# A change to a kernel

A Trainium2 kernel in raw Bass. Each change is traced through the code before it is run; then its result is given, and at the end why.

## The inputs

From the reference program:

~~~python
kernel_name = 'mk_adj_resnorm_d2_adj_r2_55b89d'
~~~

The reference program's inputs, by name, type and shape:

~~~text
x: float32 [8, 1024, 384]
adj: float32 [8, 1024, 1024]
L0_gnn_wq: float32 [384, 384]
L0_gnn_bq: float32 [384]
L0_gnn_wk: float32 [384, 384]
L0_gnn_bk: float32 [384]
L0_gnn_wv: float32 [384, 384]
L0_gnn_bv: float32 [384]
L0_gnn_wo: float32 [384, 384]
L0_gnn_bo: float32 [384]
L0_gnn_w1: float32 [384, 1536]
L0_gnn_b1: float32 [1536]
L0_gnn_w2: float32 [1536, 384]
L0_gnn_b2: float32 [384]
L0_gnn_alpha1: float32 [384]
L0_gnn_gamma1: float32 [384]
L0_gnn_alpha2: float32 [384]
L0_gnn_gamma2: float32 [384]
L1_gnn_Wq: float32 [384, 384]
L1_gnn_bq: float32 [384]
L1_gnn_Wk: float32 [384, 384]
L1_gnn_bk: float32 [384]
L1_gnn_Wv: float32 [384, 384]
L1_gnn_bv: float32 [384]
L1_gnn_beta: float32 []
~~~

## The kernel

This version passes the check below. Parts that the changes do not touch are left out, as marked.

~~~python
from contextlib import ExitStack
import concourse.bass as bass
from concourse import mybir
F32 = mybir.dt.float32
F32R = mybir.dt.float32r
ALU = mybir.AluOpType
ACT = mybir.ActivationFunctionType
P = 128
B, N, D = 8, 1024, 384
FF = 1536
QT = N // P
KT = D // P
CH = 512
NC = N // CH
TPC = CH // P
FT = FF // P
HEADS = (8, 12)
HD = (D // HEADS[0], D // HEADS[1])
GROUP = (2, 4)
VCOL = (64, 32)
RMS_EPS, LN_EPS = 1e-6, 1e-5
MASKED = -9e15
BIG = 3.0e38
STEPS = [QT * h for h in HEADS]
STEP0 = [0, STEPS[0]]
NSTEP = sum(STEPS)
GROUPS = [STEPS[l] // GROUP[l] for l in (0, 1)]
GROUP0 = [0, GROUPS[0]]
NGROUP = sum(GROUPS)
QK = 2 * KT
UNITS = ([("x", k, 0) for k in range(KT)] + [("qk", u, 0) for u in range(2)] + [("v", t, 0) for t in range(2)]
# ... lines 32 to 34 left out
PROJ = len(UNITS)
SPLIT = PROJ - QT
VLATE = PROJ - TPC
LATE = (4, 3)
PE_LATE = ({-3: (0, 1), -1: (2, 3)}, {-3: (1,), -2: (2, 3)})
DVE_LATE = ({-2: (0, 1), -1: (2,), 0: (3,)}, {-3: (1,), -2: (2, 3)})
TR = 2 * NC * KT
HU = NC * FT
LAST = 4
HIDDEN_AHEAD = 3
YS = HU - LAST - 1
ROOTS = 4 * QT
AHEAD = 3
TS = AHEAD + 1
PV_PARTS = (1, 2)
PTS = 8
AS = 2
ADJ_USES = QT // AS
STAT_LAG, LN_LAG = 1, 3
def done(kind, i, c):
    return UNITS.index((kind, i, c)) + 1
def splits_through(n):
    return sum(kind != "v" for kind, _, _ in UNITS[0:n + 1])
def bank_of(l, n):
    if n >= VLATE - 2 * l:
        return (7, 4, 5, 6, 4, 7)[n - VLATE + 2] if l == 1 else (6, 4, 5, 7)[n - VLATE]
    return ((7, 4, 5, 6, 0, 1, 2, 3) if l == 1 else (2, 3, 0, 1, 4, 5, 6, 7))[n % 8]
def last_in_bank(l, n, bank):
    return max((m for m in range(n) if bank_of(l, m) == bank), default=None)
def head_tile(h):
    return h // (P // HD[1])
EXTRA = HEADS[0] - 2
TAIL = 64 - HD[0]
def pair_col(is_k, part, pair):
    return ((2 * is_k + part) * HEADS[0] // 2 + pair) * N
def stack_col(is_k, h):
    return (is_k * HEADS[1] + h) * N
STACK_ROWS = (((0, 0), (1, 32)), ((0, 0), (1, 64)))
SHIFTED_TO = (64, 32)
HELPED = (5, 12)
COPIES = ([(u, 1, (0, 1)) for u in range(QK)],
          [(u, c, (part,)) for c in range(NC) for part in range(2) for u in range(2)]
          + [(u, 1, (part,)) for u in range(2, QK) for part in range(2)])
BIASES = 2 * 4 + 2 + 2
def halved(layer, m):
    return layer == 1 and m == 0
# ... lines 81 to 93 left out
def stack_sem(layer, m, is_k):
    return 2 if (layer, m, is_k) == (1, KT - 1, 1) else is_k
def staged(layer, m, s, queue):
    tiles = [(l, i) for l in range(layer + 1) for i in range(KT if l < layer else m + 1)]
    return 16 * sum(d[-1] == queue for l, i in tiles for w in range(2) if stack_sem(l, i, w) == s
                    for d in stack_dmas(l, i, w))
def gnn_kernel(nc, x, adj, wq0, bq0, wk0, bk0, wv0, bv0, wo, bo, w1, b1, w2, b2, al1, ga1, al2, ga2,
               wq1, bq1, wk1, bk1, wv1, bv1, beta, out):
    with ExitStack() as ctx:
        def sb(name, shape, dt=F32, at=ctx):
            return at.enter_context(nc.sbuf_tensor(name, shape, dt))
        def sem(name):
            return ctx.enter_context(nc.semaphore(name))
        def dram(name, shape):
            return nc.dram_tensor(name, shape, F32, kind="Internal").ap()
# ... lines 109 to 112 left out
        X = sb("X", [P, QT, D])
        O = sb("O", [P, QT, D])
        V = sb("V", [P, QT, D])
# ... lines 116 to 122 left out
        ident = sb("ident", [P, P])
        nmax = sb("nmax", [P, QT, HEADS[1]])
        rsum = sb("rsum", [P, QT, HEADS[1]])
        OT = sb("OT", [P, 2, P])
# ... lines 127 to 139 left out
        PT = sb("PT", [P, PTS, QT, P], at=attn)
        T = sb("T", [P, TS, N], at=attn)
        sb("below_wqk", [P, P + P], at=attn)
        maskt = sb("maskt", [P, N], at=attn)
        A = sb("A", [P, AS, N], at=attn)
# ... lines 145 to 153 left out
        ps = ctx.enter_context(nc.psum_tensor("ps", [P, 8, CH], F32))
        def f32(ap):
            return ap.bitcast(F32)
# ... lines 157 to 168 left out
        wqk_in = [sem(f"wqk_in{i}") for i in range(4)]
        wv_in = sem("wv_in")
        proj_ready = sem("proj_ready")
        proj_hi = sem("proj_hi")
        proj_done = sem("proj_done")
        stacked = [[sem(f"stacked_{w}_{e}") for w in ("q", "k", "last")] for e in ("sync", "gpsimd")]
        shifted = [sem("shifted_q"), sem("shifted_k")]
        adj_in = [sem(f"adj_in{i}") for i in range(AS)]
        mask_step = sem("mask_step")
        mask_ready = sem("mask_ready")
        scores_ready = sem("scores_ready")
        sum_ready = sem("sum_ready")
        exp_ready = sem("exp_ready")
        pt_ready = sem("pt_ready")
        pt_evacA = sem("pt_evacA")
        pt_evacB = [sem("pt_evacB_vector"), sem("pt_evacB_scalar")]
        pv_ready = sem("pv_ready")
        ot_evac = sem("ot_evac")
        ob_ready = sem("ob_ready")
        recip_ready = sem("recip_ready")
        norm_done = sem("norm_done")
        wo_in = sem("wo_in")
        ff_in = [sem(f"ff_in{f}") for f in range(FT)]
        tr_ready = sem("tr_ready")
        tr_hi = sem("tr_hi")
        tr_lo = sem("tr_lo")
        ao_ready = sem("ao_ready")
        xbo_ready = sem("xbo_ready")
        res_ready = sem("res_ready")
        sq_ready = sem("sq_ready")
        x1_ready = sem("x1_ready")
        dve_step = sem("dve_step")
        rms_ready = sem("rms_ready")
        stats_step = sem("stats_step")
        waits_passed = sem("waits_passed")
        var_ready = sem("var_ready")
        ln_ready = sem("ln_ready")
# ... lines 206 to 219 left out
        def rows(w):
            return w.rearrange("(k p) n -> p k n", p=P)
        PIECES = []
# ... lines 223 to 232 left out
            PIECES.append((rows(w2)[:, i * KT:(i + 1) * KT, :], None, [d_ff[f][:, half:2 * half] for f in fs], "tiles"))
        NP_ = len(PIECES)
        PW = 2 * KT * D
        def split_view(i, part):
            s = arena[:, (i % 3) * PW:(i % 3 + 1) * PW]
            kind = PIECES[i][3]
            if kind != "rows" and kind != "tiles":
                return s.rearrange("p (m h k c) -> p h k m c", m=KT, h=2, k=KT)[:, part]
            if kind == "rows":
                return s.rearrange("p (h k n) -> p h k n", h=2, k=KT)[:, part]
            return s.rearrange("p (f h n) -> p h f n", f=KT, h=2)[:, part]
        def raw_view(i):
            v = raw[i % 3]
            if PIECES[i][3] == "cols":
                return v.rearrange("p (k m c) -> p k m c", k=KT, m=KT)
            return v.rearrange("p (k n) -> p k n", k=KT)
        def split_parts(i, part):
            dst, src = split_view(i, part), raw_view(i)
            if PIECES[i][3] != "pairs":
                return [(dst, src)]
            heads = raw[i % 3].rearrange("p (k n) -> p k n", k=KT)
            out_ = []
            for a in range(2):
                pair = heads[:, :, 0:EXTRA * HD[0]].rearrange("p k (m a c) -> p a k m c", a=2, c=HD[0])[:, a]
                tail = heads[:, :, (EXTRA + a) * HD[0]:(EXTRA + a + 1) * HD[0]].rearrange("p k (m c) -> p k m c", c=TAIL)
                out_.append((dst[:, :, :, 64 * a:64 * a + HD[0]], pair))
                out_.append((dst[:, :, :, 64 * a + HD[0]:64 * (a + 1)], tail))
            return out_
        def all_split(q):
            return 16 * sum(piece_outs(j) for j in range(q, NP_, 3))
        def piece_outs(i):
            return len(PIECES[i][2])
        def outs_before(i):
            return sum(piece_outs(j) for j in range(i % 3, i + 1, 3))
        def stack(is_k, h):
            c = stack_col(is_k, h)
            return arena[0:96, c:c + N]
        def half_rows(is_k, part, h):
            r, c = 64 * (h % 2), pair_col(is_k, part, h // 2)
            return arena[r:r + HD[0], c:c + N]
        def v_cols(layer, h):
            return slice(h * HD[layer], (h + 1) * HD[layer])
        def last_of_group(layer, s):
            return s < STEPS[layer] and s % GROUP[layer] == GROUP[layer] - 1
        def wait_alone(eng, sem_, value):
            eng.wait_ge(sem_, value)
            eng.sem_inc(waits_passed, 1)
        def unit_weights(sp, l, u):
            sp.dma_start(f32(wqk[:, u % 4, :]), d_qk[l, u // 2, u % 2]).then_inc(wqk_in[u % 4], 16)
        def first_weights(sp, l, units):
            for u in units:
                if u < 2:
                    unit_weights(sp, l, u)
            sp.dma_start(f32(wv[:]).rearrange("p h k n -> p (h k n)"), d_v[l]).then_inc(wv_in, 16)
            for u in units:
                if u >= 2:
                    unit_weights(sp, l, u)
        def store_and_next(sp, b, t):
            sp.wait_ge(x_free, b * QT + t + 1)
            nb = (b + 1) % B
            sp.dma_start(X[:, t, :], x[nb, t * P:(t + 1) * P, :]).then_inc(x_in[t], 16)
            sp.wait_ge(out_ready, b * QT + t + 1)
            sp.dma_start(out[b, t * P:(t + 1) * P, :], O[:, t, :]).then_inc(out_done[t], 16)
        def copy_stacks(eng, b, l, u, chunk, parts, mine):
# ... lines 297 to 301 left out
            else:
                wait_alone(eng, proj_done, b * 2 * PROJ + l * PROJ + n)
            for row, n, part, col, at, c, queue in stack_dmas(l, m, is_k):
                if queue == mine and part in parts and (c == chunk or not halved(l, m)):
                    eng.dma_start(f32(arena[at:at + n, col + cols.start:col + cols.stop]),
                                  f32(staging(l, u, part)[row:row + n, cols])
                                  ).then_inc(stacked[queue][stack_sem(l, m, is_k)], 16)
        def shift_unit(copy, u):
            is_k, at = u % 2, SHIFTED_TO[u % 2]
            for j in range(P // HD[1]):
                col = stack_col(is_k, u // 2 * (P // HD[1]) + j)
                mm = copy(arena[at:at + HD[1], col:col + N], f32(staging(1, u, 0)[j * HD[1]:(j + 1) * HD[1], :]))
            mm.then_inc(shifted[is_k], 1)
        def wait_stacks(eng, b, l, m, is_k):
            for s in (is_k,) if stack_sem(l, m, is_k) == is_k else (is_k, 2):
                for queue in range(2):
                    eng.wait_ge(stacked[queue][s], b * staged(1, KT - 1, s, queue) + staged(l, m, s, queue))
        def o_space(i):
            return O[:].rearrange("p t n -> p (t n)")[:, i * N:(i + 1) * N]
        def staging(l, u, part):
            if l == 0:
                return arena[:, pair_col(u % 2, part, u // 2):pair_col(u % 2, part, u // 2) + N]
            if u != QK - 1:
                return stg[:, u % 2, part, :]
            return o_space(2 * part).bitcast(F32R)
        def adj_rows(l, t):
            return o_space(1) if l == 1 and t == 0 else A[:, (t + 1 - l) % AS, :]
        def t_slot(l, s):
            if l == 0:
                return T0[:, s % TS, :]
            return PT[:, 2 + s, :, :].rearrange("p k q -> p (k q)") if s < 2 else T[:, s % TS, :]
        def pt_slot(i):
            return (i + PTS // 2) % PTS
        def acts_b(l, i):
            return (i % 4 == 1 or i % 12 == 7) if l == 1 else i % 2 == 1
        def t_bank(i, part):
            return 4 + (2 * i + part) % 3
        def evacs_b(l, i, by):
            return sum(acts_b(l, j) == by for j in range(i))
        def wait_evac_b(eng, b, l, i, by):
            count = sum(evacs_b(l_, STEPS[l_], by) for l_ in (0, 1))
            eng.wait_ge(pt_evacB[by], b * count + l * evacs_b(0, STEPS[0], by) + evacs_b(l, i, by))
        def copied_at(l, i):
            G = GROUP[l]
            return i // G - 1 if G < i < STEPS[l] + G and i % G == G - 1 else None
        def scaled_at(l, i):
            return copied_at(l, i - 1)
        def rms(link, b, idx, t, gain):
            nc.vector.wait_ge(rms_ready, b * 2 * QT + idx + 1)
            link(nc.vector.scalar_tensor_tensor(out=O[:, t, :], in0=O[:, t, :], scalar=stat[:, t, 2:3], in1=gain,
                                                op0=ALU.mult, op1=ALU.mult))
        def layer_stats(b, src, idx, t):
            nc.vector.bn_stats(stat[:, t, 4:10], src).then_inc(stats_step, 1)
            wait_alone(nc.vector, stats_step, b * 2 * QT + idx + 1)
            nc.vector.bn_aggr(stat[:, t, 10:12], stat[:, t, 4:10]).then_inc(var_ready, 1)
        def layer_norm(b, src, dst, idx, t):
            nc.vector.wait_ge(ln_ready, b * 2 * QT + idx + 1)
            return nc.vector.tensor_scalar(dst, src, stat[:, t, 10:11], stat[:, t, 12:13], ALU.subtract, ALU.mult)
        def inverse_root(pool, b, n, src, eps, dst):
            nc.gpsimd.tensor_tensor(src, src, eps, ALU.add).then_inc(root_step, 1)
            pool.wait_ge(root_step, b * ROOTS + n)
            return nc.gpsimd.tensor_tensor(dst, src, powc, ALU.pow)
        def lo_tr(dve, b, k):
            c, kt = k % (NC * KT) // KT, k % KT
            dve.wait_ge(tr_hi, b * TR + k + 1)
            dve.tensor_tensor(xT1[:, c, 1, kt, :], ps[:, tr_bank(k), :], f32(xT1[:, c, 0, kt, :]), ALU.subtract
                              ).then_inc(tr_lo, 1)
        def tail_sum(dve, b, t):
            dve.wait_ge(pre2_ready, b * QT + t + 1)
            dve.wait_ge(y_rows, b * QT + t + 1)
            dve.tensor_tensor(O[:, t, :], ps[:, t % TPC, 0:D], O[:, t, :], ALU.add).then_inc(res_ready, 1)
        def tail_norms(dve, b, link, t):
            rms(link, b, QT + t, t, al2_b)
            dve.wait_ge(pool_step, b * QT + t + 1)
            link(dve.tensor_tensor(O[:, t, :], O[:, t, :], X[:, t, :], ALU.add))
            layer_stats(b, O[:, t, :], t, t)
        def tail_end(dve, b, t):
            layer_norm(b, O[:, t, :], X[:, t, :], t, t).then_inc(x_ready, 1)
        def lo_unit(dve, b, l, n):
            kind, i, c = UNITS[n]
            src, sl = ps[:, bank_of(l, n), :], slice(c * CH, (c + 1) * CH)
            if kind == "v":
                dve.wait_ge(proj_ready, b * 2 * PROJ + l * PROJ + n + 1)
                dve.tensor_tensor(V[:, i, :], src[:, 0:D], bvb[:, l, :], ALU.add).then_inc(proj_done, 1)
                return
            splits = sum(kind_ != "v" for kind_, _, _ in UNITS[0:n + 1])
            dve.wait_ge(proj_hi, b * 2 * SPLIT + l * SPLIT + splits)
            if kind == "x":
                dve.tensor_tensor(xT[:, 1, i, sl], src, f32(xT[:, 0, i, sl]), ALU.subtract).then_inc(proj_done, 1)
            else:
                m, is_k = i // 2, i % 2
                if (l, i, c) == (1, QK - 1, 0):
                    dve.wait_ge(mask_ready, b * QT + 1)
                dve.scalar_tensor_tensor(
                    out=staging(l, i, 1)[:, sl], in0=src, scalar=bqk[:, l % 2, is_k, m:m + 1],
                    in1=f32(staging(l, i, 0)[:, sl]), op0=ALU.add, op1=ALU.subtract).then_inc(proj_done, 1)
        def feed_forward(b, link):
            dve = nc.vector
            for k in range(KT, NC * KT):
                lo_tr(dve, b, k)
            def x1(t):
                rms(link, b, t, t, al1_b)
                dve.tensor_tensor(O[:, t, :], O[:, t, :], ga1_b, ALU.add).then_inc(x1_ready, 1)
            for t in range(QT):
                dve.wait_ge(xbo_ready, b * QT + t + 1)
                dve.wait_ge(ao_ready, b * QT + t + 1)
                dve.tensor_tensor(O[:, t, :], ps[:, ao_bank(t), 0:D], X[:, t, :], ALU.add).then_inc(res_ready, 1)
                if t >= 2:
                    x1(t - 2)
# ... lines 411 to 438 left out
        def tr_bank(k):
            if k < NC * KT:
                return k
            return (7, 0, 1)[k % KT] if k < NC * KT + KT else 7
        def ao_bank(t):
            return (6 + t) % 8
        def out_stats(b, t):
            nc.vector.wait_ge(x_free, b * QT + t + 1)
            layer_stats(b, O[:, t, :], QT + t, t)
        def transposed_unit(pe, k):
            c, kt = k % (NC * KT) // KT, k % KT
            for j in range(TPC):
                mm = pe.transpose(ps[:, tr_bank(k), j * P:(j + 1) * P], O[:, c * TPC + j, kt * P:(kt + 1) * P], ident[:])
            mm.then_inc(tr_ready, 1)
        block = ctx.enter_context(nc.Block())
        @block.sync
        def _(sp):
            for t in range(QT):
                sp.dma_start(X[:, t, :], x[0, t * P:(t + 1) * P, :]).then_inc(x_in[t], 16)
            for i in range(NP_ + 2):
# ... lines 459 to 463 left out
                if j >= 0:
                    sp.wait_ge(w_lo, j + 1)
                    s = arena[:, (j % 3) * PW:(j % 3 + 1) * PW].rearrange("p (d n) -> p d n", d=piece_outs(j))
                    for d, dst in enumerate(PIECES[j][2]):
                        sp.dma_start(dst, f32(s[:, d, :])).then_inc(split_out[j % 3], 16)
                if j == NP_ - 4:
                    for q in range(3):
# ... lines 471 to 474 left out
            with nc.Fori(0, B, engines=[sp.engine], hint_back_edge=True) as b:
                for l in (0, 1):
# ... lines 477 to 481 left out
                    for u, c, parts in COPIES[l]:
                        copy_stacks(sp, b, l, u, c, parts, 0)
                        if u + 4 < QK and c == 1 and 1 in parts:
                            sp.wait_ge(proj_ready, b * 2 * PROJ + l * PROJ + done("qk", u, 1))
                            unit_weights(sp, l, u + 4)
                        if u == 3 and 1 in parts:
                            sp.dma_start(adj_rows(l, l), adj[b, l * P:(l + 1) * P, :]).then_inc(adj_in[l], 16)
                    for t in range(1 + l, QT):
                        if t >= AS:
                            sp.wait_ge(sum_ready, b * NSTEP + STEP0[l] + (t - AS + 1) * HEADS[l])
                        sp.dma_start(adj_rows(l, t), adj[b, t * P:(t + 1) * P, :]).then_inc(adj_in[t % AS], 16)
                        if l == 1 and t >= 3:
                            store_and_next(sp, b, t - 3)
                    if l == 0:
                        sp.wait_ge(sum_ready, b * NSTEP + STEPS[0])
                        sp.dma_start(f32(wos[:]).rearrange("p h k n -> p (h k n)"), d_o).then_inc(wo_in, 16)
                        sp.wait_ge(scores_ready, b * NSTEP + STEPS[0])
                        for f in range(FT):
                            w = 2 * half
                            sp.dma_start(f32(arena[:, f * w:(f + 1) * w]), d_ff[f]).then_inc(ff_in[f], 16)
                    else:
                        store_and_next(sp, b, QT - 3)
                        wait_alone(sp, mask_ready, b * QT + QT)
                        wait_alone(sp, sum_ready, b * NSTEP + NSTEP - HEADS[1])
                        for u in range(2):
                            unit_weights(sp, 0, u)
                        sp.wait_ge(sum_ready, b * NSTEP + NSTEP)
                        wait_alone(sp, pt_ready, b * 2 * NSTEP + 2 * NSTEP)
                        first_weights(sp, 0, range(2, 4))
                        for t in range(QT - 2, QT):
# ... lines 512 to 514 left out
            for i in range(4):
                sp.wait_ge(wqk_in[i], 16 * (2 * B * (2 if i < 2 else 1) + 1))
            sp.wait_ge(wv_in, 16 * (2 * B + 1))
            for t in range(QT):
                sp.wait_ge(x_in[t], 16 * (B + 1))
        @block.gpsimd
        def _(pool):
            nc.gpsimd.memset(ident[:], 0.0).then_inc(ident_zero, 1)
            pool.wait_ge(ident_zero, 1)
            nc.gpsimd.affine_select(out=ident[:], in_=ident[:], compare_op=ALU.not_equal, fill=1.0, base=0,
# ... lines 525 to 551 left out
            with nc.Fori(0, B, engines=[pool.engine], hint_back_edge=True) as b:
# ... lines 553 to 562 left out
                for t in range(QT):
                    pool.wait_ge(tr_ready, b * TR + NC * KT + (t // TPC + 1) * KT)
                    nc.gpsimd.tensor_tensor(O[:, t, :], O[:, t, :], b2_b, ALU.add).then_inc(pre2_ready, 1)
                n = QT
# ... lines 567 to 575 left out
                def mask(t):
                    rows_, m = adj_rows(1, t), maskt[:]
                    if t == 1:
                        pool.wait_ge(proj_ready, b * 2 * PROJ + PROJ + done("qk", QK - 1, 1))
                    pool.wait_ge(mask_ready, b * QT + t)
                    wait_alone(pool, adj_in[t % AS], b * 32 * ADJ_USES + 16 * (ADJ_USES + t // AS + 1))
                    nc.gpsimd.tensor_scalar(m, rows_, 0.0, MASKED, ALU.is_le, ALU.mult).then_inc(mask_step, 1)
                    wait_alone(pool, mask_step, b * 2 * (QT - 1) + 2 * t - 1)
                    nc.gpsimd.tensor_scalar(rows_, rows_, betac[:, 0:1], None, ALU.mult).then_inc(mask_step, 1)
                    pool.wait_ge(mask_step, b * 2 * (QT - 1) + 2 * t)
                    nc.gpsimd.tensor_tensor(rows_, rows_, m, ALU.add).then_inc(mask_ready, 1)
                for u, c, parts in COPIES[1]:
                    copy_stacks(pool, b, 1, u, c, parts, 1)
                for t in range(1, QT + 2):
                    if t < QT:
                        mask(t)
                    if t >= 2:
                        pool.wait_ge(norm_done, b * NGROUP + GROUP0[1] + (t - 1) * (HEADS[1] // GROUP[1]))
                        nc.gpsimd.tensor_tensor(O[:, t - 2, :], O[:, t - 2, :], X[:, t - 2, :], ALU.add).then_inc(x_free, 1)
                        pool.wait_ge(var_ready, b * 2 * QT + QT + t - 1)
# ... lines 596 to 598 left out
        def _(act):
# ... lines 600 to 603 left out
            for i in range(NP_):
# ... lines 605 to 611 left out
                for dst, src in split_parts(i, 0):
                    mm = nc.scalar.copy(dst, src)
                mm.then_inc(w_hi, 1)
            def hi_unit(b, l, n):
                kind, i, c = UNITS[n]
                if kind == "v":
                    return
                act.wait_ge(proj_ready, b * 2 * PROJ + l * PROJ + n + 1)
                src, sl = ps[:, bank_of(l, n), :], slice(c * CH, (c + 1) * CH)
                if kind == "x":
                    nc.scalar.copy(xT[:, 0, i, sl], src).then_inc(proj_hi, 1)
                else:
                    m, is_k = i // 2, i % 2
# ... lines 625 to 636 left out
            def hi_tr(b, k):
                act.wait_ge(tr_ready, b * TR + k + 1)
                nc.scalar.copy(xT1[:, k % (NC * KT) // KT, 0, k % KT, :], ps[:, tr_bank(k), :]).then_inc(tr_hi, 1)
            with nc.Fori(0, B, engines=[act.engine], hint_back_edge=True) as b:
                for l in (0, 1):
# ... lines 642 to 644 left out
                    for i in range(-2, n + GROUP[l] + 2):
                        g = copied_at(l, i)
                        if g is not None:
                            act.wait_ge(pv_ready, b * NGROUP + GROUP0[l] + g + 1)
                            if g >= 2:
                                act.wait_ge(ob_ready, b * NGROUP + GROUP0[l] + g - 1)
                            nc.scalar.copy(OT[:, g % 2, :], ps[:, 7, 0:P]).then_inc(ot_evac, 1)
                        if i == n:
                            for k in range(KT):
                                if l == 0:
                                    hi_tr(b, k)
                                else:
                                    hi_unit(b, 2, k)
                        if 0 <= i < n:
                            act.wait_ge(pt_ready, b * 2 * NSTEP + 2 * (STEP0[l] + i) + 1)
                            if i >= PTS:
                                act.wait_ge(pv_ready, b * NGROUP + GROUP0[l] + (i - PTS) // GROUP[l] + 1)
                            if l == 1 and i == PTS // 2:
                                for q in range(2):
                                    wait_stacks(act, b, l, KT - 1, q)
                            nc.scalar.copy(PT[:, pt_slot(i), 0:4, :], ps[:, t_bank(i, 0), :].rearrange("p (k q) -> p k q", k=4)
                                           ).then_inc(pt_evacA, 1)
                            if acts_b(l, i):
                                act.wait_ge(pt_ready, b * 2 * NSTEP + 2 * (STEP0[l] + i) + 2)
                                nc.scalar.copy(PT[:, pt_slot(i), 4:8, :],
                                               ps[:, t_bank(i, 1), :].rearrange("p (k q) -> p k q", k=4)
                                               ).then_inc(pt_evacB[1], 1)
                        s = i + 2
                        if s < n:
                            t, h = s // HEADS[l], s % HEADS[l]
                            act.wait_ge(sum_ready, b * NSTEP + STEP0[l] + s + 1)
                            nc.scalar.activation(t_slot(l, s), t_slot(l, s), ACT.Exp, bias=nmax[:, t, h:h + 1],
                                                 scale=-1.0, accum_out=rsum[:, t, h:h + 1]).then_inc(exp_ready, 1)
                    if l == 0:
                        def square(idx, t):
                            act.wait_ge(res_ready, b * 2 * QT + idx + 1)
                            if idx >= 1:
                                act.wait_ge(sq_ready, b * 2 * QT + idx)
                            nc.scalar.activation(sq, O[:, t, :], ACT.Square, scale=float(D) ** -0.5,
                                                 accum_out=stat[:, t, 0:1]).then_inc(sq_ready, 1)
                        for k in range(KT, NC * KT):
                            hi_tr(b, k)
                        for t in range(QT):
                            if t == QT - 1:
                                for k in range(KT):
                                    hi_tr(b, NC * KT + k)
                            square(t, t)
                        for k in range(HU):
# ... lines 693 to 713 left out
        def _(dve):
            dve.wait_ge(consts_in, 16 * 8)
            for i in range(NP_):
                dve.wait_ge(w_hi, i + 1)
                for (dst, src), (hi, _) in zip(split_parts(i, 1), split_parts(i, 0)):
                    mm = nc.vector.tensor_tensor(dst, src, f32(hi), ALU.subtract)
                mm.then_inc(w_lo, 1)
            for q in range(3):
                dve.wait_ge(split_out[q], all_split(q))
            for n in range(KT):
                lo_unit(dve, 0, 0, n)
            LINKS = QT * 3 + 1
            with nc.Fori(0, B, engines=[dve.engine], hint_back_edge=True) as b:
                chain = [0]
                def link(ins):
                    chain[0] += 1
                    ins.then_inc(dve_step, 1)
                    dve.wait_ge(dve_step, b * LINKS + chain[0])
                for l in (0, 1):
# ... lines 733 to 745 left out
                    for i in range(-AHEAD, n + G + 2 + LN_LAG + 1):
                        g = scaled_at(l, i)
                        if g is not None:
                            t, h0 = g * G // HEADS[l], g * G % HEADS[l]
                            dve.wait_ge(recip_ready, b * NGROUP + GROUP0[l] + g + 1)
                            dve.wait_ge(ob_ready, b * NGROUP + GROUP0[l] + g + 1)
                            nc.vector.tensor_tensor(
                                O[:, t, h0 * hd:(h0 + G) * hd].rearrange("p (h d) -> p h d", h=G),
# ... lines 754 to 757 left out
                        if s < n:
                            t, h = s // HEADS[l], s % HEADS[l]
                            if h == 0:
                                if l == 1:
                                    dve.wait_ge(mask_ready, b * QT + t + 1)
                                else:
                                    dve.wait_ge(adj_in[t % AS], b * 32 * ADJ_USES + 16 * (t // AS + 1))
                            if s >= TS:
                                dve.wait_ge(pt_ready, b * 2 * NSTEP + 2 * (STEP0[l] + s - TS) + 2)
                            if l == 1 and s == 0:
                                wait_stacks(dve, b, 1, 1, 1)
                            wait_alone(dve, scores_ready, b * NSTEP + STEP0[l] + s + 1)
                            nc.vector.tensor_tensor_reduce(
                                t_slot(l, s).rearrange("p (a n) -> p a n", a=2), ps[:, 2 * (s % 2):2 * (s % 2) + 2, :],
                                adj_rows(l, t).rearrange("p (a n) -> p a n", a=2), -1.0, BIG, ALU.add, ALU.min,
                                nmax[:, t, h:h + 1]).then_inc(sum_ready, 1)
                        for v in DVE_LATE[l].get(i, ()):
                            lo_unit(dve, b, l, VLATE + v)
                        if 0 <= i < n and not acts_b(l, i):
                            dve.wait_ge(pt_ready, b * 2 * NSTEP + 2 * (STEP0[l] + i) + 2)
                            if i >= PTS:
                                dve.wait_ge(pv_ready, b * NGROUP + GROUP0[l] + (i - PTS) // G + 1)
                            if l == 1 and i == PTS // 2:
                                for q in range(2):
                                    wait_stacks(dve, b, l, KT - 1, q)
                            nc.vector.tensor_copy(PT[:, pt_slot(i), 4:8, :],
                                                  ps[:, t_bank(i, 1), :].rearrange("p (k q) -> p k q", k=4)
                                                  ).then_inc(pt_evacB[0], 1)
                        if i == n:
                            for k in range(KT):
                                if l == 0:
                                    lo_tr(dve, b, k)
                                else:
                                    lo_unit(dve, b, 2, k)
                        if i >= 2 and last_of_group(l, i - 2):
                            g = (i - 2) // G
                            t, h0 = g * G // HEADS[l], g * G % HEADS[l]
                            dve.wait_ge(exp_ready, b * NSTEP + STEP0[l] + i - 1)
                            nc.vector.reciprocal(rsum[:, t, h0:h0 + G], rsum[:, t, h0:h0 + G]).then_inc(recip_ready, 1)
                        if l == 1:
                            for lag, part in ((STAT_LAG, out_stats), (LN_LAG, layer_norm)):
                                e = i - G - 2 - lag
                                if 0 <= e < n and e % HEADS[1] == HEADS[1] - 1:
                                    t = e // HEADS[1]
                                    if part is out_stats:
                                        out_stats(b, t)
                                    else:
                                        layer_norm(b, O[:, t, :], O[:, t, :], QT + t, t).then_inc(out_ready, 1)
                    if l == 0:
# ... lines 807 to 809 left out
        def _(pe):
            pe.wait_ge(consts_ready, 1)
            def split_product(dst, a_hi, a_lo, b_hi, b_lo, first, last):
                pe.matmul(dst, a_hi, b_hi, start=first, stop=False)
                pe.matmul(dst, a_hi, b_lo, start=False, stop=False)
                return pe.matmul(dst, a_lo, b_hi, start=False, stop=last)
            def project(b, l, n):
                kind, i, c = UNITS[n]
                at = bank_of(l, n)
                bank = ps[:, at, :]
                before = last_in_bank(l, n, at)
                if before is not None:
                    pe.wait_ge(proj_done, b * 2 * PROJ + l * PROJ + before + 1)
                elif l == 1:
                    if 1 <= n <= 3:
                        pe.wait_ge(h_hi, b * HU + HU - 3 + n)
                    elif at < 4:
                        pe.wait_ge(res_ready, b * 2 * QT + QT + TPC + at + 1)
                if kind == "x":
                    for j in range(TPC):
                        t = c * TPC + j
                        if i == 0:
                            if l != 1:
                                pe.wait_ge(x_in[t], b * 16 + 16 + l // 2 * 16)
                            else:
                                pe.wait_ge(x_ready, b * QT + t + 1)
                        mm = pe.transpose(bank[:, j * P:(j + 1) * P], X[:, t, i * P:(i + 1) * P], ident[:])
                elif kind == "qk":
                    if c == 0:
                        per = (2 if i % 4 < 2 else 1)
                        pe.wait_ge(wqk_in[i % 4], b * 32 * per + l * 16 * per + 16 * (i // 4 + 1))
                    if i == 0:
                        pe.wait_ge(proj_done, b * 2 * PROJ + l * PROJ + done("x", KT - 1, c))
                    w = wqk[:, i % 4, :].rearrange("p (h k c) -> p h k c", h=2, k=KT)
                    sl = slice(c * CH, (c + 1) * CH)
                    for k in range(KT):
                        mm = split_product(bank, w[:, 0, k, :], w[:, 1, k, :], xT[:, 0, k, sl], xT[:, 1, k, sl],
                                           k == 0, k == KT - 1)
                else:
                    if i == 0:
                        pe.wait_ge(wv_in, b * 32 + l * 16 + 16)
                    sl = slice(i * P, (i + 1) * P)
                    for k in range(KT):
                        mm = split_product(bank[:, 0:D], xT[:, 0, k, sl], xT[:, 1, k, sl], wv[:, 0, k, :], wv[:, 1, k, :],
                                           k == 0, k == KT - 1)
                mm.then_inc(proj_ready, 1)
            for n in range(KT):
                project(0, 0, n)
            with nc.Fori(0, B, engines=[pe.engine], hint_back_edge=True) as b:
                for l in (0, 1):
                    for n in range(KT, PROJ - LATE[l]):
                        project(b, l, n)
                    n, G, vc = STEPS[l], GROUP[l], VCOL[l]
                    pe.wait_ge(proj_done, b * 2 * PROJ + l * PROJ + 1 + max(last_in_bank(l, VLATE, a) for a in range(4)))
                    for i in range(-AHEAD, n + G + 2):
                        s = i + AHEAD
                        if l == 0 and s < n and s % 2 == 0:
                            t, h = s // HEADS[0], s % HEADS[0]
                            if s >= 2:
                                pe.wait_ge(sum_ready, b * NSTEP + s)
                            if t == 0 and h < EXTRA:
                                pe.wait_ge(proj_done, b * 2 * PROJ + done("qk", h + 1, 1))
                            elif t == 0:
                                for q in range(2):
                                    wait_stacks(pe, b, 0, KT - 1, q)
                            for c in range(NC):
                                sl = slice(c * CH, (c + 1) * CH)
                                for p, (qp, kp) in enumerate(((0, 0), (1, 0), (0, 1))):
                                    for j in range(2):
                                        mm = pe.matmul(ps[:, 2 * j + c, :], half_rows(0, qp, h + j)[:, t * P:(t + 1) * P],
                                                       half_rows(1, kp, h + j)[:, sl], start=(p == 0), stop=(p == 2))
                                        if c == NC - 1 and p == 2:
                                            mm.then_inc(scores_ready, 1)
                        if l == 1 and s < n:
                            t, h = s // HEADS[l], s % HEADS[l]
                            if s >= 2:
                                pe.wait_ge(sum_ready, b * NSTEP + STEP0[l] + s - 1)
                            if t == 0 and h * HD[1] % P == 0:
                                for q in range(2):
                                    wait_stacks(pe, b, 1, head_tile(h), q)
                                for q in range(2):
                                    pe.wait_ge(shifted[q], b * KT + head_tile(h) + 1)
                            for c in range(NC):
                                sl = slice(c * CH, (c + 1) * CH)
                                mm = pe.matmul(ps[:, 2 * (s % 2) + c, :], stack(0, h)[:, t * P:(t + 1) * P],
                                               stack(1, h)[:, sl], start=True, stop=True)
                            mm.then_inc(scores_ready, 1)
                        for v in PE_LATE[l].get(i, ()):
                            project(b, l, VLATE + v)
                        if 0 <= i < n:
                            pe.wait_ge(exp_ready, b * NSTEP + STEP0[l] + i + 1)
                            for part in range(2):
                                if 2 * i + part < 3:
                                    pe.wait_ge(proj_done, b * 2 * PROJ + l * PROJ + 1 + last_in_bank(l, PROJ, t_bank(i, part)))
                                if part == 0 and i >= 2:
                                    wait_evac_b(pe, b, l, i - 1, acts_b(l, i - 2))
                                if part == 1 and i >= 1:
                                    pe.wait_ge(pt_evacA, b * NSTEP + STEP0[l] + i)
                                for k in range(4):
                                    kk = part * 4 + k
                                    mm = pe.transpose(ps[:, t_bank(i, part), k * P:(k + 1) * P],
                                                      t_slot(l, i)[:, kk * P:(kk + 1) * P], ident[:])
                                mm.then_inc(pt_ready, 1)
                        g = copied_at(l, i)
                        if g is not None:
                            pe.wait_ge(ot_evac, b * NGROUP + GROUP0[l] + g + 1)
                            pe.transpose(ps[:, 7, 0:P], OT[:, g % 2, :], ident[:]).then_inc(ob_ready, 1)
                        if i == n:
                            pe.wait_ge(sum_ready, b * NSTEP + STEP0[l] + n)
                            if l == 0:
                                pe.wait_ge(norm_done, b * NGROUP + GROUPS[0] // NC)
                            for k in range(KT):
                                if l == 0:
                                    transposed_unit(pe, k)
                                else:
                                    project(b, 2, k)
                        every = G // PV_PARTS[l]
                        if G <= i < n + G and i % every == 0:
                            g, part = i // G - 1, i % G // every
                            if part == 0:
                                pe.wait_ge(pt_evacA, b * NSTEP + STEP0[l] + i)
                                for by in range(2):
                                    wait_evac_b(pe, b, l, i, by)
                                if g >= 1:
                                    pe.wait_ge(norm_done, b * NGROUP + GROUP0[l] + g)
                                else:
                                    pe.wait_ge(proj_done, b * 2 * PROJ + (l + 1) * PROJ)
                            for k in range(part * QT // PV_PARTS[l], (part + 1) * QT // PV_PARTS[l]):
                                for j in range(G):
# ... lines 939 to 942 left out
                            if part == PV_PARTS[l] - 1:
                                mm.then_inc(pv_ready, 1)
                    def last_banks_read():
                        pe.wait_ge(norm_done, b * NGROUP + GROUP0[l] + GROUPS[l])
                    if l == 1:
                        last_banks_read()
                    if l == 0:
                        pe.wait_ge(wo_in, b * 16 + 16)
                        for t in range(QT):
# ... lines 952 to 955 left out
                            for k in range(KT):
                                mm = split_product(ps[:, ao_bank(t), 0:D], xT1[:, c, 0, k, sl], xT1[:, c, 1, k, sl],
                                                   wos[:, 0, k, :], wos[:, 1, k, :], k == 0, k == KT - 1)
                            mm.then_inc(ao_ready, 1)
                            if t == 0:
                                last_banks_read()
# ... lines 962 to 967 left out
                        def hidden(k):
                            c, f = k // FT, k % FT
                            if f == 0:
                                pe.wait_ge(tr_lo, b * TR + NC * KT + (c + 1) * KT)
                            if c == 0:
                                pe.wait_ge(ff_in[f], b * 16 + 16)
# ... lines 974 to 978 left out
                            for kk in range(KT):
                                mm = split_product(ps[:, 4 + k % 3, :], w[:, 0, kk, :], w[:, 1, kk, :],
                                                   xT1[:, c, 0, kk, :], xT1[:, c, 1, kk, :], kk == 0, kk == KT - 1)
                            mm.then_inc(h_ready, 1)
                        def result(k, tiles):
                            c, f = k // FT, k % FT
                            w = arena[:, f * 2 * half + half:(f + 1) * 2 * half].rearrange("p (h n) -> p h n", h=2)
                            for j in tiles:
                                if c > 0 and f == 0:
                                    pe.wait_ge(res_ready, b * 2 * QT + QT + (c - 1) * TPC + j + 1)
                                sl = slice(j * P, (j + 1) * P)
                                mm = split_product(ps[:, j, 0:D], hT[:, k % LAST, 0, sl], hT[:, k % LAST, 1, sl],
                                                   w[:, 0, :], w[:, 1, :], f == 0, f == FT - 1)
                                if f == FT - 1:
                                    mm.then_inc(y_rows, 1)
                            return mm
                        for k in range(HIDDEN_AHEAD):
                            hidden(k)
                        for k in range(HU - LAST):
                            pe.wait_ge(h_lo, b * HU + k + 1)
                            mm = result(k, range(TPC))
                            if k != FT - 1:
                                mm.then_inc(y_step, 1)
                            hidden(k + HIDDEN_AHEAD)
                            if k < KT:
                                pe.wait_ge(x1_ready, b * QT + QT)
                                if k > 0:
                                    pe.wait_ge(tr_lo, b * TR + NC * KT + KT + k)
                                transposed_unit(pe, NC * KT + KT + k)
                        for k in range(HU - LAST + HIDDEN_AHEAD, HU):
# ... lines 1009 to 1017 left out
_INS = ['x', 'adj'] + ['L0_gnn_' + n for n in _L0] + ['L1_gnn_' + n for n in _L1]
def kernel(**inputs):
# ... lines 1020 to 1025 left out
    for name in _INS:
# ... lines 1027 to 1030 left out
        args.append(nc.dram_tensor(f"in_{name}", a.shape, _mybir.dt.from_np(a.dtype), kind="ExternalInput").ap())
    o = nc.dram_tensor("out_0", (B, N, D), _mybir.dt.float32, kind="ExternalOutput").ap()
# ... lines 1033 to 1036 left out
~~~

## The check

Each version is built for the chip and then run in the instruction-level simulator with its race detector on. The run must end, and the outputs must be finite and agree with the reference within bounds. A version can fail by a data race, a semaphore race, a deadlock, NaN or inf, wrong values, a read of memory that it has not written, or a refusal by the build. The simulator fills memory that was never written with NaN and refuses most reads of bytes that still belong to an earlier tile. The race detector takes semaphore waits and drains, with what follows from them, as order. Queue order serves between TensorE's matmuls and transposes, except in the row-tile case below; on another engine it does not order a compute instruction's write after an earlier compute instruction's read, whatever the distance. It also counts as data races, when nothing orders them, two engines on one PSUM bank and 32-partition quadrant, reads included; two matmuls from different row tiles of one tiling mode into one bank and quadrant; and two Pool instructions in which different Q7 cores both read or both write the same 16 partitions, the cores being counted from each operand's start partition. A wait on an engine's compute instruction covers its earlier compute instructions. Most reads of SBUF or PSUM bytes last written under another tensor's name are refused, padding included.

## Change 1, to the kernel above

~~~diff
--- before.py
+++ after.py
@@ -336,6 +336,11 @@
             return (i % 4 == 1 or i % 12 == 7) if l == 1 else i % 2 == 1
         def t_bank(i, part):
             return 4 + (2 * i + part) % 3
+        def pt_half(l, i, part):
+            dst, src = PT[:, pt_slot(i), :, :], ps[:, t_bank(i, part), :]
+            if l == 0:
+                return dst[:, :, part * 64:part * 64 + 64], src.rearrange("p (k q) -> p k q", k=QT)
+            return dst[:, part * 4:part * 4 + 4, :], src.rearrange("p (k q) -> p k q", k=4)
         def evacs_b(l, i, by):
             return sum(acts_b(l, j) == by for j in range(i))
         def wait_evac_b(eng, b, l, i, by):
@@ -662,13 +667,10 @@
                             if l == 1 and i == PTS // 2:
                                 for q in range(2):
                                     wait_stacks(act, b, l, KT - 1, q)
-                            nc.scalar.copy(PT[:, pt_slot(i), 0:4, :], ps[:, t_bank(i, 0), :].rearrange("p (k q) -> p k q", k=4)
-                                           ).then_inc(pt_evacA, 1)
+                            nc.scalar.copy(*pt_half(l, i, 0)).then_inc(pt_evacA, 1)
                             if acts_b(l, i):
                                 act.wait_ge(pt_ready, b * 2 * NSTEP + 2 * (STEP0[l] + i) + 2)
-                                nc.scalar.copy(PT[:, pt_slot(i), 4:8, :],
-                                               ps[:, t_bank(i, 1), :].rearrange("p (k q) -> p k q", k=4)
-                                               ).then_inc(pt_evacB[1], 1)
+                                nc.scalar.copy(*pt_half(l, i, 1)).then_inc(pt_evacB[1], 1)
                         s = i + 2
                         if s < n:
                             t, h = s // HEADS[l], s % HEADS[l]
@@ -780,9 +782,7 @@
                             if l == 1 and i == PTS // 2:
                                 for q in range(2):
                                     wait_stacks(dve, b, l, KT - 1, q)
-                            nc.vector.tensor_copy(PT[:, pt_slot(i), 4:8, :],
-                                                  ps[:, t_bank(i, 1), :].rearrange("p (k q) -> p k q", k=4)
-                                                  ).then_inc(pt_evacB[0], 1)
+                            nc.vector.tensor_copy(*pt_half(l, i, 1)).then_inc(pt_evacB[0], 1)
                         if i == n:
                             for k in range(KT):
                                 if l == 0:
@@ -853,6 +853,46 @@
                         mm = split_product(bank[:, 0:D], xT[:, 0, k, sl], xT[:, 1, k, sl], wv[:, 0, k, :], wv[:, 1, k, :],
                                            k == 0, k == KT - 1)
                 mm.then_inc(proj_ready, 1)
+            def pair_scores(b, s, c):
+                t, h = s // HEADS[0], s % HEADS[0]
+                if c == 0:
+                    if s >= 2:
+                        pe.wait_ge(sum_ready, b * NSTEP + s)
+                    if t == 0 and h < EXTRA:
+                        pe.wait_ge(proj_done, b * 2 * PROJ + done("qk", h + 1, 1))
+                    elif t == 0:
+                        for q in range(2):
+                            wait_stacks(pe, b, 0, KT - 1, q)
+                sl = slice(c * CH, (c + 1) * CH)
+                for p, (qp, kp) in enumerate(((0, 0), (1, 0), (0, 1))):
+                    for j in range(2):
+                        mm = pe.matmul(ps[:, 2 * j + c, :], half_rows(0, qp, h + j)[:, t * P:(t + 1) * P],
+                                       half_rows(1, kp, h + j)[:, sl], start=(p == 0), stop=(p == 2))
+                        if c == NC - 1 and p == 2:
+                            mm.then_inc(scores_ready, 1)
+            def head_rows(b, i, g, j):
+                at = slice(64 * j, 64 * j + 64)
+                if j == 0:
+                    pe.wait_ge(ot_evac, b * NGROUP + g + 1)
+                mm = pe.transpose(ps[:, 7, at], OT[at, g % 2, :], ident[at, at])
+                if j == 1:
+                    mm.then_inc(ob_ready, 1)
+            def row_transposes(b, i):
+                for part in range(2):
+                    if 2 * i + part < 3:
+                        pe.wait_ge(proj_done, b * 2 * PROJ + 1 + last_in_bank(0, PROJ, t_bank(i, part)))
+                if i >= 2:
+                    wait_evac_b(pe, b, 0, i - 1, acts_b(0, i - 2))
+                if i >= 1:
+                    pe.wait_ge(pt_evacA, b * NSTEP + i)
+                pe.wait_ge(exp_ready, b * NSTEP + i + 1)
+                for k in range(QT):
+                    for j in range(2):
+                        at = slice(64 * j, 64 * j + 64)
+                        mm = pe.transpose(ps[:, t_bank(i, j), k * 64:(k + 1) * 64],
+                                          t_slot(0, i)[at, k * P:(k + 1) * P], ident[at, at])
+                        if k == QT - 1:
+                            mm.then_inc(pt_ready, 1)
             for n in range(KT):
                 project(0, 0, n)
             with nc.Fori(0, B, engines=[pe.engine], hint_back_edge=True) as b:
@@ -863,23 +903,9 @@
                     pe.wait_ge(proj_done, b * 2 * PROJ + l * PROJ + 1 + max(last_in_bank(l, VLATE, a) for a in range(4)))
                     for i in range(-AHEAD, n + G + 2):
                         s = i + AHEAD
-                        if l == 0 and s < n and s % 2 == 0:
-                            t, h = s // HEADS[0], s % HEADS[0]
-                            if s >= 2:
-                                pe.wait_ge(sum_ready, b * NSTEP + s)
-                            if t == 0 and h < EXTRA:
-                                pe.wait_ge(proj_done, b * 2 * PROJ + done("qk", h + 1, 1))
-                            elif t == 0:
-                                for q in range(2):
-                                    wait_stacks(pe, b, 0, KT - 1, q)
+                        if l == 0 and i < 0 and s % 2 == 0:
                             for c in range(NC):
-                                sl = slice(c * CH, (c + 1) * CH)
-                                for p, (qp, kp) in enumerate(((0, 0), (1, 0), (0, 1))):
-                                    for j in range(2):
-                                        mm = pe.matmul(ps[:, 2 * j + c, :], half_rows(0, qp, h + j)[:, t * P:(t + 1) * P],
-                                                       half_rows(1, kp, h + j)[:, sl], start=(p == 0), stop=(p == 2))
-                                        if c == NC - 1 and p == 2:
-                                            mm.then_inc(scores_ready, 1)
+                                pair_scores(b, s, c)
                         if l == 1 and s < n:
                             t, h = s // HEADS[l], s % HEADS[l]
                             if s >= 2:
@@ -896,7 +922,9 @@
                             mm.then_inc(scores_ready, 1)
                         for v in PE_LATE[l].get(i, ()):
                             project(b, l, VLATE + v)
-                        if 0 <= i < n:
+                        if l == 0 and 0 <= i < n:
+                            row_transposes(b, i)
+                        if l == 1 and 0 <= i < n:
                             pe.wait_ge(exp_ready, b * NSTEP + STEP0[l] + i + 1)
                             for part in range(2):
                                 if 2 * i + part < 3:
@@ -911,7 +939,13 @@
                                                       t_slot(l, i)[:, kk * P:(kk + 1) * P], ident[:])
                                 mm.then_inc(pt_ready, 1)
                         g = copied_at(l, i)
-                        if g is not None:
+                        if l == 0 and i >= 0:
+                            for c in range(NC):
+                                if s < n and s % 2 == 0:
+                                    pair_scores(b, s, c)
+                                if g is not None:
+                                    head_rows(b, i, g, c)
+                        elif g is not None:
                             pe.wait_ge(ot_evac, b * NGROUP + GROUP0[l] + g + 1)
                             pe.transpose(ps[:, 7, 0:P], OT[:, g % 2, :], ident[:]).then_inc(ob_ready, 1)
                         if i == n:
~~~

### Trace

1. Hunks in order.
 - Hunk 1 adds `pt_half(l, i, part)`: views of `PT` and bank `t_bank(i, part)`. Layer 0 now splits by query columns (64 + 64), layer 1 by key blocks as before.
 - Hunk 2 (ScalarE): both evacuations use `pt_half`; `pt_evacA` and `pt_evacB[1]` are kept.
 - Hunk 3 (VectorE): the same for `pt_evacB[0]`.
 - Hunk 4 (TensorE): adds `pair_scores`, `head_rows` and `row_transposes`, touching banks 0-3, bank 7, banks 4-6, and `scores_ready`, `ob_ready`, `pt_ready`.
 - Hunk 5: the inline layer 0 score block goes; only `i < 0` trips issue scores there.
 - Hunk 6: layer 0 transposes go to `row_transposes`.
 - Hunk 7: for layer 0, `i >= 0`, scores and the transpose of `OT` are interleaved over `c`.

2. Shapes of `pt_half`. For layer 0 the destination `dst[:, :, part*64:part*64+64]` is [128, 8, 64]; the source is 512 columns viewed as k=8, q=64. `row_transposes` writes `ps[:, t_bank(i, j), k*64:(k+1)*64]` from `t_slot(0, i)[64j:64j+64, k*128:(k+1)*128]`. The result is [128 keys, 64 queries], so word (k, q) is query 64j+q of key block k. It lands at `PT[:, slot, k, 64j+q]`, the same place as before. Both halves together cover the whole slot. Everything remains fp32. Values agree.

3. Do the two row tiles of `row_transposes` share a bank? Input rows 0-63 and 64-127 make j=0 and j=1 different 64-row tiles. Banks for (j=0, j=1): i=0 gives 4, 5; i=1 gives 6, 4; i=2 gives 5, 6; i=3 gives 4, 5. Within a step they differ. Across steps a bank changes row tile, so a wait is needed:
 - i=1, j=1 in bank 4 follows i=0, j=0: `pt_evacA >= b*NSTEP + 1` orders it.
 - i=2, j=0 in bank 5 follows i=0, j=1: `wait_evac_b(pe, b, 0, 1, acts_b(0, 0))` covers the evacuation of step 0.
 - i=2, j=1 in bank 6 follows i=1, j=0: `pt_evacA >= b*NSTEP + 2`.
 - Step 63 uses banks 4 and 5, with the same pattern.
All waits stand ahead of the first transpose, and each evacuation itself waited on `pt_ready`. First use after projections is held by the `proj_done` waits for `2*i + part < 3`, the same three cases. These banks are clean.

4. `pt_ready` counts. Each step increments once on the last j=0 transpose and once on the last j=1 transpose, giving 2i+1 and 2i+2 as the readers expect. The j=1 increment is issued last. Could it arrive before the j=0 one? The Trainium skill's tensor-engine page says matmuls start and end in program order, and `scores_ready` already counts two row tiles the same way. The T-slot rewrite by VectorE waits for 2*(s-4)+2, which is after both. This does not open a fault on the printed lines.

5. Does moving scores behind transposes deadlock? Trips i=-3 and i=-1 issue pairs 0/1 and 2/3. Trip i=1 transposes step 1, then issues pair 4/5 after `sum_ready >= 4`; VectorE reaches sum 3 at its trip 0, needing no `pt_ready`. TensorE step 4 needs exp 4, hence sum 4 and score 4, issued at trip 1. At trip 3, pair 6/7 waits for `sum_ready >= 6`, VectorE's trip 2. `ot_evac >= 1` comes from ScalarE's trip 3, which needs the PV of TensorE's trip 2. VectorE waits for `ob_ready >= 1` only at trip 4. The last pair, s=62, is issued at i=59. No cycle appears.

6. The removed score block's waits: `sum_ready`, `proj_done` for `h + 1`, and `wait_stacks` all reappear under `c == 0`. The c=1 matmuls are behind them. Their banks are `2*j + c`: row tile 0 has banks 0 and 1, row tile 64 has banks 2 and 3, as before. So one row tile per bank holds there.

7. `head_rows`. The old line was one 128-row transpose, `pe.transpose(ps[:, 7, 0:P], OT[:, g % 2, :], ident[:])`. The new one is:
 `at = slice(64 * j, 64 * j + 64)`
 `mm = pe.transpose(ps[:, 7, at], OT[at, g % 2, :], ident[at, at])`
For j=0 the input is `OT[0:64, g%2, 0:128]` with identity rows 0-63; the output is [128, 64], bank 7, columns 0-63, partitions 0-127. For j=1 the input is rows 64-127; the output is bank 7, columns 64-127, again partitions 0-127. Values are right: the union is the full transpose. Operands are in range and start at partitions 0 and 64.

8. Question: what orders the j=1 write after the j=0 write? They come from row tiles 0 and 64 of the same 64-row mode and hit one bank in all four quadrants; disjoint columns do not separate them. The only wait in `head_rows` is under `j == 0`: `ot_evac >= b*NGROUP + g + 1`. None precedes j=1. The Trainium skill's PSUM page says different row tiles cannot access one PSUM bank at the same time, that software must synchronise them, and that such pairs raise the collision error or give wrong sums.

9. Does the interleaved work separate them? `copied_at(0, i)` gives g at odd i from 3 to 65. At i=3, s=6, so the queue is: scores c=0, head j=0, scores c=1 (six matmuls, alternating row tiles 0 and 64), head j=1. Those six matmuls carry no wait, since `pair_scores` waits only for `c == 0`. They write banks 1 and 3, so they share no bytes with bank 7. Row tile 64's chain is not tied to row tile 0's head write by a semaphore. Distance alone is all the middle trips have, and queue order does not serve across row tiles.

10. The final trips are worse. At i=61, s=64 is not below n=64, so `pair_scores` is skipped: the loop over `c` issues head j=0, checks nothing, and issues head j=1 immediately. The same happens at i=63 and i=65. These pairs are adjacent in the queue, in bank 7, across all quadrants, from row tiles 0 and 64. So the claim does not depend on whether the six matmuls of step 9 would count as separation.

11. Other users of bank 7. `ot_evac` is waited for before j=0, so the PV sums were read before overwriting, and j=1 inherits that wait. VectorE reads after `ob_ready`, incremented on j=1; in-order completion covers j=0. The next PV group waits for `norm_done`. The left-out lines of the PV product decide none of this, because the collision is between two printed transposes.

12. Weighing. Shapes, values, `pt_ready` counts, banks 4-6 and progress through the semaphores hold. What fails is the split of the `OT` transpose: two row tiles write one PSUM bank and quadrant with no semaphore between them, from the first group (i=3) with only distance, and at i=61, 63 and 65 with none. The forecast is a data race on bank 7, reported as a PSUM bank conflict. The remaining doubt is whether the detector treats the spaced pairs as overlapping, which the adjacent tail pairs largely remove.

Verdict before the run: it fails with a data race (chance of passing: 12 in 100).

### Result

The version failed with a data race.

~~~text
PsumBankConflict: PSUM bank conflict (core 0): PE WRITE(ps) and the earlier PE WRITE(ps) both use PSUM bank 7, partitions 0-31, and nothing orders them: the earlier instruction is PE instruction #327 and engine PE is only synchronized with PE instructions through #304. PSUM collision: two Tensor Engine matmuls from different row tiles (stationary operands at SBUF partitions 0 and 64, tiling mode 64x128) write the same PSUM bank quadrant (partitions 0-127 and 0-127) without ordering. The PE array runs different row tiles of one tiling mode concurrently; on trn2 this is NRT error 1004 (PSUM_COLLISION) at 4 or more fp32 columns per matmul and silently wrong sums at 1-2 columns.
Prior Instruction I-7105 :  PE Matmult wait:S[ot_evac]>=R[PE_tmp_7102] out=[dt.float32@ps_set+3584:[[4096, 128], [1, 64]]] in=[dt.float32@ident_set:[[128, 64], [1, 64]], dt.float32@OT_set:[[256, 64], [1, 128]]] start_tensor_calc=True stop_tensor_calc=True is_transpose=True tile_size=(64, 128) tile_position=(0, 0) 
Current Instruction I-7112 :  PE Matmult out=[dt.float32@ps_set+3648:[[4096, 128], [1, 64]]] in=[dt.float32@ident_set+8256:[[128, 64], [1, 64]], dt.float32@OT_set+16384:[[256, 64], [1, 128]]] start_tensor_calc=True stop_tensor_calc=True is_transpose=True tile_size=(64, 128) tile_position=(64, 0)  update:S[ob_ready]++1
~~~

## Trying a fix

Step 8 found it. I-7105 (#327) is the j=0 transpose in `head_rows`, I-7112 the j=1 one; offset 3584 starts bank 7. TensorE is synchronized only through #304. A wait on the j=0 write's own increment, ahead of j=1, is what is missing.

~~~diff
--- before.py
+++ after.py
@@ -186,4 +186,5 @@
         ot_evac = sem("ot_evac")
         ob_ready = sem("ob_ready")
+        ob_half = sem("ob_half")
         recip_ready = sem("recip_ready")
         norm_done = sem("norm_done")
@@ -875,7 +876,8 @@
                 if j == 0:
                     pe.wait_ge(ot_evac, b * NGROUP + g + 1)
+                else:
+                    pe.wait_ge(ob_half, b * GROUPS[0] + g + 1)
                 mm = pe.transpose(ps[:, 7, at], OT[at, g % 2, :], ident[at, at])
-                if j == 1:
-                    mm.then_inc(ob_ready, 1)
+                mm.then_inc(ob_ready if j == 1 else ob_half, 1)
             def row_transposes(b, i):
                 for part in range(2):
~~~

Each of the 32 layer 0 groups raises `ob_half` once, before its own wait, so the count `b * GROUPS[0] + g + 1` is exact and cannot deadlock. Banks 0-3 keep one row tile each, and banks 4-6 change row tile behind evacuation waits. The next head write follows `ot_evac`. One semaphore is added. What remains is a later fault hidden by this one, perhaps in a left-out overlay of `PT`, which seems unlikely. Chance of passing: 88 in 100.

The patched version passed the check.

The run confirms that waiting for the j=0 write orders the pair; no second fault showed, and the patched version was not run on a chip. It cures the fault and keeps both 64-row halves. It gives up the overlap between the halves of one `OT` transpose. The other new row tiles need no such wait: in `row_transposes` the evacuation waits already order them.

## Why change 1 failed

The rule comes from the check and the PSUM page: different row tiles of one tiling mode may not write one bank and quadrant at once, and neither queue order nor disjoint columns separate them. Before the change, the single 128-row transpose into `ps[:, 7, 0:P]` left no second row tile to order. A chip would be exposed too: the message and the page give error 1004 from 4 columns per matmul.

The trace in hindsight. Step 8 decided it. Step 9 put the first such pair at i=3 with six unwaited matmuls between, which agrees with the six ids between I-7105 and I-7112. The odd trips 3 to 65, the bank cycle of step 3 and the bare pairs at i=61, 63 and 65 recount correctly. Step 12's doubt about "spaced pairs" is likely settled: the ids fit one, and it was reported. Step 5's VectorE trips rest on a left-out definition of `s`; the patched version, which keeps that interleaving, ran to its end.

To carry over. When one TensorE transpose is split into 64-row halves that write the same PSUM bank, check that a wait that proves the first half complete, or an explicit drain, stands ahead of the second half; disjoint columns, queue order and matmuls in between do not order different row tiles of one tiling mode.
